# A change to a kernel

A Trainium2 kernel in Tile. Each change is traced through the code before it is run; then its result is given, and at the end why.

## The inputs

The reference program's inputs, by name, type and shape:

~~~text
x: float32 [8, 64, 64, 96]
L0_conv_in_proj_w: float32 [384, 96]
L0_conv_conv_w: float32 [192, 1, 3, 3]
L0_conv_conv_b: float32 [192]
L0_conv_x_proj_w: float32 [4, 38, 192]
L0_conv_dt_projs_w: float32 [4, 192, 6]
L0_conv_dt_projs_b: float32 [4, 192]
L0_conv_A_logs: float32 [768, 16]
L0_conv_Ds: float32 [768]
L0_conv_norm_g: float32 [192]
L0_conv_norm_b: float32 [192]
L0_conv_out_proj_w: float32 [96, 192]
L1_conv_in_proj_w: float32 [96, 384]
L1_conv_conv_w: float32 [192, 1, 3, 3]
L1_conv_conv_b: float32 [192]
L1_conv_x_proj_w: float32 [192, 38]
L1_conv_dt_proj_w: float32 [6, 192]
L1_conv_dt_proj_b: float32 [192]
L1_conv_A_log: float32 [192, 16]
L1_conv_D_skip: float32 [192]
L1_conv_out_proj_w: float32 [192, 96]
L1_conv_ln_g: float32 [192]
L1_conv_ln_b: float32 [192]
~~~

## The kernel

This version passes the check below. Parts that the changes do not touch are left out, as marked.

~~~python
import math
from contextlib import ExitStack, contextmanager
import concourse.bass as bass
import concourse.tile as tile
from concourse import mybir
from concourse._compat import with_exitstack
F32 = mybir.dt.float32
AF = mybir.ActivationFunctionType
ALU = mybir.AluOpType
PSUM = bass.MemoryType.PSUM
LATE = "in0", "in1", "cw0", "cw1", "cb0", "cb1", "spread", "pick"
NB, HH, WW, C = 8, 64, 64, 96
L = HH * WW
NH = 2
D = NH * C
N, R, K = 16, 6, 4
T = 1024
NT = L // T
MM = 512
SUB = T // MM
P = 128
Q = 4
GC = 32
GS = P // GC
# ... lines 25 to 31 stand in the diff
SETS = 4
AHEAD_BC = 4
PER = NG * NS
HEAD = 160
HN = K * HEAD
HEADS = HEAD, 40, 24, 16
OFFSETS = [2 * sum(HEADS[:i]) for i in range(len(HEADS))]
BLOCK = 2 * sum(HEADS)
HT = 2 * BLOCK
# ... lines 41 to 44 left out
def two_ss2d_layers(ctx: ExitStack, tc: tile.TileContext, t: dict, out: bass.AP):
    nc = tc.nc
    const = ctx.enter_context(tc.tile_pool(name="const", bufs=1))
    keep = ctx.enter_context(tc.tile_pool(name="keep", bufs=1))
    dram = ctx.enter_context(tc.tile_pool(name="dram", bufs=1, space=bass.MemoryType.DRAM))
    small = ctx.enter_context(tc.tile_pool(name="small", bufs=2))
    psum = psum_y = None
    @contextmanager
    def rotating(sums=2):
        nonlocal psum, psum_y
        with (
            tc.tile_pool(name="psum", bufs=2, space=PSUM) as psum,
            tc.tile_pool(name="psum_y", bufs=sums, space=PSUM) as psum_y,
# ... lines 58 to 93 left out
    for l in range(2):
        taps.append(const.tile([C + 1, NH, 9, C], F32, name=f"taps{l}"))
        nc.gpsimd.memset(taps[l][C:], 0.0)
        with tc.tile_pool(name="setup", bufs=1) as pool:
# ... lines 98 to 131 left out
            nc.tensor.matmul(got[name][:C, 0:1], w["group"], src, start=True, stop=True)
# ... lines 133 to 137 left out
        def tiny(out, src, func=AF.Identity, **more):
# ... lines 139 to 161 left out
        stages, got = group_norm_stages(st, bank)
        nc.scalar.preload_act_table_set("natural_log_exp_and_others")
        for stage in stages:
# ... lines 165 to 168 left out
    def padded(pool, name, first=True, rows=HH + 2):
# ... lines 170 to 193 left out
        def by_pe(r):
            ps = bank("ps_cv")
            for tap in range(9):
                nc.tensor.matmul(
                    ps[:C, :],
                    w[f"tap{l}"][:, tap, :],
                    tap_of(xn, r, step, tap),
                    start=tap == 0,
                    stop=tap == 8,
                )
            bias = w[f"cb{l}"][:, 0:1]
            at = slice(r * WW, (r + step) * WW)
            nc.scalar.activation(xc[:, 0, at], ps[:C, :], AF.Silu, bias=bias)
# ... lines 207 to 259 left out
        rows = T // WW
# ... lines 261 to 276 left out
        rows = T // WW
        at = xn[:, 1 + i * rows : 1 + (i + 1) * rows, 1 : 1 + WW]
        src = grid(x1T[:, i * T : (i + 1) * T])
        nc.vector.tensor_scalar(at, src, norm[0], norm[1], ALU.subtract, ALU.mult)
    def conv_second(x1T, st, xc, staged=None):
        with (
            tc.tile_pool(name="conv", bufs=1) as pool,
            tc.tile_pool(name="pmm", bufs=4, space=PSUM) as pmm,
            tc.tile_pool(name="ptap", bufs=1, space=PSUM) as ptap,
        ):
            bank = lambda name: pmm.tile([P, MM], F32, tag="mm", name=name)
# ... lines 288 to 303 left out
    def local(ap, by_column, start, n):
        if not by_column:
            return ap[:, start : start + n]
        cols = ap.rearrange("p (a b) -> p b a", b=T // HH)
        return cols[:, start // HH : (start + n) // HH, :]
# ... lines 309 to 311 left out
        far, far_col = xc_far[b]
        nc.sync.dma_start(far[:, h, at], v)
        rows = slice(at.start // WW, at.stop // WW)
# ... lines 315 to 320 left out
        t0 = unit["t0"]
        unit["u"] = upool.tile([C, NH, T], F32, name="u")
        src = xc_far[b][unit["column"]]
        nc.sync.dma_start(unit["u"], src[:, :, t0 : t0 + T])
    def skip_term(unit, h, y):
        t0 = unit["t0"]
        nc.scalar.mul(y[:, h, t0 : t0 + T], unit["u"][:, h, :], w["dsum0"][:, h : h + 1])
    def like(ap, by_column):
        return ap.rearrange("p (a b) -> p a b", b=HH) if by_column else ap
    def scan_parts(b):
        units, jobs, sets = [], [], []
        for k in range(K):
            order = range(NT) if k < 2 else range(NT - 1, -1, -1)
            for nth, i in enumerate(order):
# ... lines 335 to 337 left out
                for h in range(NH):
                    jobs.append(dict(unit=unit, h=h))
                    for g in range(NG):
                        group = dict(unit=unit, job=jobs[-1], h=h, g=g)
                        sets += [
                            dict(unit=unit, group=group, i=i, first=h == g == i == 0)
                            for i in range(NS)
                        ]
        if b >= 1:
            unit, more_jobs, more = short_parts(b - 1)
            units, jobs, sets = units + [unit], jobs + more_jobs, sets + more
        x_dbl = [dram.tile([2 * ROWS, L], F32, name=f"x_dbl{c}", bufs=2) for c in "rc"]
        return units, jobs, sets, x_dbl
    def short_parts(b):
        unit = dict(short=True, nth=None, n=HT, b=b)
        jobs, sets = [], []
        for h in range(NH):
            jobs.append(dict(unit=unit, h=h))
            for g in range(NG):
                group = dict(unit=unit, job=jobs[-1], h=h, g=g)
                sets.append(dict(unit=unit, group=group, i=0, first=False))
        return unit, jobs, sets
    def scan_rows(b, y, parts, plan, rows, beside):
# ... lines 361 to 366 stand in the diff
            tc.tile_pool(name="pacc", bufs=1, space=PSUM) as pacc,
            tc.tile_pool(name="pmisc", bufs=1, space=PSUM) as pmisc,
        ):
            units, jobs, sets, x_dbl = parts
            total = len(sets)
# ... lines 372 to 378 stand in the diff
                for n in range(-AHEAD, max(total + 4, max(plan, default=0) + 1)):
                    at = lambda i: sets[n + i] if 0 <= n + i < total else None
                    m, j = divmod(n + 1, PER)
                    if j == 0 and 0 <= m < len(jobs):
                        stages = []
                        if m + 2 < len(jobs):
                            prepare = short_ready if jobs[m + 2]["unit"]["short"] else ready_by_time
                            stages += prepare(x_dbl, jobs[m + 2], arena, pmisc)
                            unit = jobs[m + 2]["unit"]
                            if not unit["short"] and unit["k"] == 0:
                                h = jobs[m + 2]["h"]
                                stages.append((14, lambda u=unit, h=h: skip_term(u, h, y)))
                        if m // NH + 2 < len(units):
                            unit = units[m // NH + 2]
                            if m % NH == 0 and not unit["short"]:
                                stages.append((6, lambda u=unit: load_u(b, u)))
# ... lines 395 to 413 stand in the diff
                    read_out(at(-1), work)
                    early(at(2), work)
                    late = (n + 1) % NS == 0
                    if not late:
                        collect(at(-3), y, pacc)
                    for stage in plan.pop(n, []):
                        stage()
                    if late:
# ... lines 422 to 425 left out
    def place(i, k):
        start = k // 2 * BLOCK + OFFSETS[i] + k % 2 * HEADS[i]
        return slice(start, start + HEADS[i])
    def head_of(i, k):
        return slice(0, HEADS[i]) if k < 2 else slice(HEAD - HEADS[i], HEAD)
    def extend(ap):
        pairs = ap.rearrange("p (d a) -> p d a", d=2)
        for i in range(1, NS):
            for d in range(2):
                src = pairs[:, d, : 2 * HEAD].rearrange("p (k a) -> p k a", a=HEAD)
                dst = blocks(ap, i)[:, d, :].rearrange("p (k a) -> p k a", a=HEADS[i])
                nc.scalar.copy(dst, src[:, :, head_of(i, 2 * d)])
    def load_channels(rep, src):
        for s in range(GS):
            nc.sync.dma_start(rep[GC * s : GC * (s + 1)], src)
    def load_states(rep, src):
        for s in range(GS):
# ... lines 443 to 457 stand in the diff
    def replicate(s, x_dbl, loads):
        if s and s["group"]["h"] == 0 and s["group"]["g"] == 0 and not s["unit"]["short"]:
# ... lines 460 to 466 stand in the diff
    def replicate_short(s, c, loads):
        if s and s["unit"]["short"] and s["group"]["h"] == 0 and s["group"]["g"] == 0:
            unit = s["unit"]
            rep = loads.tile([P, T], F32, tag="bc_rep", name=f"{c}_rep", bufs=ring(s))
            unit[c, 0] = rep[:, :HT]
            at = R if c == "b" else R + N
# ... lines 473 to 478 stand in the diff
        src = x_dbl[k % 2][k // 2 * ROWS :, t0 : t0 + T]
        nc.sync.dma_start(unit["x_dbl"][: R + 1, :], src[: R + 1, :])
    def projection(x_dbl, unit, piece, pmisc):
        k, t0, col = unit["k"], unit["t0"], unit["column"]
        kept = x_dbl[k % 2]
        def product(s):
            at = slice(s * MM, (s + 1) * MM)
            unit["ps"] = pmisc.tile([P, MM], F32, tag="mm", name="ps_proj0")
            for hh in range(NH):
                nc.tensor.matmul(
                    unit["ps"][: 2 * ROWS, :],
                    w["wx0"][:, k % 2, hh, :],
                    local(unit["u"][:, hh, :], col, s * MM, MM),
# ... lines 492 to 494 left out
        def take(s):
            if s == 0:
                unit["x_dbl"] = piece.tile([2 * ROWS, T], F32, name="x_dbl0")
            nc.scalar.activation(
                unit["x_dbl"][:, s * MM : (s + 1) * MM],
                unit["ps"][: 2 * ROWS, :],
                AF.Identity,
                bias=w["one_rows"],
            )
            if s == SUB - 1:
                nc.sync.dma_start(kept[:, t0 : t0 + T], unit["x_dbl"])
        if k >= 2:
            return [(6, lambda: low_rows(x_dbl, unit, piece))]
        return [
            (2, lambda: product(0)),
            (3, lambda: take(0)),
            (3, lambda: product(1)),
            (4, lambda: take(1)),
# ... lines 513 to 528 stand in the diff
        halves = [slice(s * MM, (s + 1) * MM) for s in range(SUB)]
        def argument(s):
            job["ps"] = pmisc.tile([P, MM], F32, tag="mm", name="ps_dt0")
            nc.tensor.matmul(
                job["ps"][:C, :],
                w["dtw0"][:, k, h * C : (h + 1) * C],
                unit["x_dbl"][: R + 1, halves[s]],
                start=True,
                stop=True,
            )
        def parts(s):
            if s == 0:
                job["dt"] = piece.tile([C, T], F32, name="dt0")
                job["z"] = piece.tile([C, T], F32, name="z0")
            nc.scalar.activation(job["dt"][:, halves[s]], job["ps"][:C, :], AF.Relu)
            nc.scalar.activation(job["z"][:, halves[s]], job["ps"][:C, :], AF.Abs)
        def exponential():
            nc.scalar.activation(job["z"], job["z"], AF.Exp, scale=-1.0)
        def logarithm():
# ... lines 548 to 554 stand in the diff
        def sums():
            z, ln = job["z"], job["ln"]
            nc.vector.tensor_tensor(z, z, job["dtu"], ALU.add)
            nc.vector.tensor_tensor(ln, ln, z, ALU.add)
            nc.vector.tensor_tensor(ln, ln, job["dt"], ALU.add)
            job["dt"] = ln
        return [
            (0, lambda: argument(0)),
            (1, lambda: parts(0)),
            (1, lambda: argument(1)),
            (2, lambda: parts(1)),
            (3, exponential),
            (4, rounded),
            (5, rounding),
            (6, logarithm),
            (10, sums),
            (13, lambda: take_product(job)),
            (15, lambda: store_deltas(job)),
        ]
    def ready_by_time(x_dbl, job, arena, pmisc):
        unit, h = job["unit"], job["h"]
# ... lines 576 to 581 left out
        def argument(s):
            ps = pmisc.tile([P, MM], F32, tag="mm", name="ps_dt0")
            job["ps"] = ps[:, : BLOCKS * C].rearrange("p (j c) -> p j c", c=C)
            for j in range(BLOCKS):
                at = (s * BLOCKS + j) * P
                nc.tensor.matmul(
                    job["ps"][:, j, :],
                    unit["x_dbl"][: R + 1, at : at + P],
                    w["dtw0"][:, k, h * C : (h + 1) * C],
                    start=True,
                    stop=True,
                )
        def parts(s):
            if s == 0:
                job["z"], job["relu"] = term(0), term(1)
            nc.scalar.activation(of(s, "relu"), job["ps"], AF.Relu)
            nc.scalar.activation(of(s, "z"), job["ps"], AF.Abs)
        def exponential():
            nc.scalar.activation(job["z"], job["z"], AF.Exp, scale=-1.0)
        def rounded():
            job["e"] = term(2)
            nc.scalar.activation(job["e"], job["z"], AF.Identity, bias=1.0)
        def rounding():
            nc.scalar.activation(job["e"], job["e"], AF.Identity, bias=1.0, scale=-1.0)
        def logarithm():
# ... lines 607 to 610 left out
        def total(s):
            job["ps"] = pmisc.tile([P, MM], F32, tag="mm", name="ps_sp0")
            for j in range(BLOCKS):
                for i, name in enumerate(("z", "e", "ln", "relu")):
                    nc.tensor.matmul(
                        job["ps"][:C, j * P : (j + 1) * P],
                        job[name][:, s * BLOCKS + j, :],
                        w["whole_eye"],
                        is_transpose=True,
                        start=i == 0,
                        stop=i == 3,
# ... lines 622 to 647 stand in the diff
        def product(s):
            unit["ps"] = pmisc.tile([P, MM], F32, tag="mm", name="ps_short")
            at = halves[s]
            for hh in range(NH):
                nc.tensor.matmul(
                    unit["ps"][: R + 2 * N, : at.stop - at.start],
# ... lines 654 to 658 left out
        def take(s):
            if s == 0:
                unit["x_dbl"] = piece.tile([2 * ROWS, T], F32, name="x_dbl0")
            at, m = halves[s], R + 2 * N
            nc.scalar.copy(unit["x_dbl"][:m, at], unit["ps"][:m, : at.stop - at.start])
            if s == 1:
                unit["far"] = dram.tile([m, HT], F32, name="x_dbl1_short", bufs=2)
                nc.sync.dma_start(unit["far"], unit["x_dbl"][:m, :HT])
# ... lines 667 to 672 left out
    def short_ready(x_dbl, job, arena, pmisc):
        unit, h = job["unit"], job["h"]
        halves = [slice(d * BLOCK, (d + 1) * BLOCK) for d in range(2)]
        def bank(s, name):
            job["ps"] = pmisc.tile([P, MM], F32, tag="mm", name=name)
# ... lines 678 to 681 left out
        def argument(s):
            job["v"] = bank(s, "ps_dt1")
            lhs = w["dtw1"][:, 0, h * C : (h + 1) * C]
            nc.tensor.matmul(job["v"], lhs, unit["x_dbl"][:R, halves[s]], start=True, stop=True)
        def parts(s):
            if s == 0:
                job["dt"], job["z"] = tile_of("dt0"), tile_of("z0")
            bias = w["dtb1"][:, 0, h : h + 1]
            nc.scalar.activation(job["dt"][:, halves[s]], job["v"], AF.Relu, bias=bias)
            nc.scalar.activation(job["z"][:, halves[s]], job["v"], AF.Abs, bias=bias)
# ... lines 692 to 694 left out
            job["dtu"] = tile_of("dtu0")
# ... lines 696 to 703 left out
        def total(s):
            job["v"] = bank(s, "ps_sp1")
            for i, term in enumerate(("z", "dtu", "ln", "dt")):
                nc.tensor.matmul(
                    job["v"],
                    w["eye"],
                    job[term][:, halves[s]],
                    start=i == 0,
                    stop=i == 3,
                )
        def delta(s):
            nc.scalar.copy(job["ln"][:, halves[s]], job["v"])
        def product():
            nc.gpsimd.tensor_tensor(job["dtu"], job["ln"], xs[unit["b"]][:, h, :], ALU.mult)
# ... lines 718 to 723 left out
                job["cum"] = tile_of("dt0")
# ... lines 725 to 728 left out
        def lowest():
            extend(job["cum"])
            last = small.tile([C, NS * K], F32, name="last_short")
            for i in range(NS):
                for d in range(2):
# ... lines 734 to 737 left out
                    nc.scalar.activation(
# ... lines 739 to 741 left out
                        scale=w["least1"][:, h, i : i + 1],
# ... lines 743 to 746 left out
        def store():
# ... lines 748 to 752 left out
            for c in ("dt", "dtu", "cum"):
                job[f"{c}_far"] = dram.tile([C, HT], F32, name=f"{c}_short", bufs=3)
                nc.sync.dma_start(job[f"{c}_far"], job[c])
        return [
            (1, lambda: argument(0)),
            (2, lambda: parts(0)),
            (2, lambda: argument(1)),
            (3, lambda: parts(1)),
            (3, exponential),
            (4, logarithm),
            (4, rounded),
            (5, rounding),
            (6, lambda: total(0)),
            (7, lambda: delta(0)),
            (7, lambda: total(1)),
            (8, lambda: delta(1)),
            (8, lambda: running(1)),
            (8, lambda: again(0)),
            (9, product),
            (9, lambda: running(0)),
            (10, lowest),
            (11, store),
# ... lines 775 to 784 stand in the diff
            for i in range(NS):
                rate = w["a1"][:, column(s) + i :][:, :1]
                src = blocks(s["group"]["dt"], i)
                nc.scalar.activation(blocks(s["decay"], i), src, AF.Exp, scale=rate)
            return
        rate = s["unit"]["k"] * (D // GC * NS) + column(s)
        rate = w["a0"][:, rate : rate + 1]
        nc.scalar.activation(s["decay"], s["group"]["dt"], AF.Exp, scale=rate)
    def gate(s):
        if s and s["unit"]["short"]:
            for i in range(NS):
                rate = w["a1_half"][:, column(s) + i :][:, :1]
                cum = blocks(s["group"]["cum"], i)
                nc.scalar.activation(cum, cum, AF.Tanh, bias=half_log, scale=rate)
    def drive(s, short, pdrive):
        if s and s["i"] == 0 and s["unit"]["short"] == short:
            s["group"]["drive"] = pdrive.tile([P, T], F32, name="drive")[:, : s["unit"]["n"]]
            nc.scalar.copy(s["group"]["drive"], s["group"]["dtu"])
    def early(s, work):
        if s and by_gpsimd(s):
            s["buf"] = work.tile([P, T], F32, name="set", bufs=SETS)[:, : s["unit"]["n"]]
            b = s["unit"]["b", s["i"]]
            nc.gpsimd.tensor_tensor(s["buf"], s["group"]["dtu"], b, ALU.mult)
# ... lines 808 to 818 stand in the diff
                buf, s["group"]["cum"], 1.0, buf, ALU.add, ALU.mult
            )
            for d in (slice(0, BLOCK), slice(HT - 1, BLOCK - 1, -1)):
                nc.vector.tensor_tensor_scan(
                    buf[:, d], s["decay"][:, d], buf[:, d], 0.0, ALU.mult, ALU.add
                )
            return
        s["last"] = state[:, column(s) : column(s) + 1]
# ... lines 827 to 833 stand in the diff
        )
    def keep_state(s):
        if s and not s["unit"]["short"] and s["unit"]["nth"] < NT - 1:
            nc.scalar.copy(s["last"], s["buf"][:, edge(s["unit"])])
    def read_out(s, work):
        if s:
            s["out"] = work.tile([P, T], F32, name="out", bufs=4)[:, : s["unit"]["n"]]
            nc.gpsimd.tensor_tensor(s["out"], s["buf"], s["unit"]["c", s["i"]], ALU.mult)
    def collect(s, y, pacc):
        if not s:
            return
        unit, group = s["unit"], s["group"]
        h, g = group["h"], group["g"]
        if s["i"] == 0:
            group["acc"] = pacc.tile([P, MM], F32, name="acc0")
        if unit["short"]:
            for k in range(K):
                for i in range(NS):
                    nc.tensor.matmul(
                        group["acc"][GC * k : GC * (k + 1), head_of(i, k)],
# ... lines 854 to 857 left out
                        skip_group_check=True,
# ... lines 859 to 861 left out
        parts = [(group["acc"][GC * a : GC * (a + 1), :n], a * n) for a in range(Q)]
# ... lines 863 to 872 left out
        for acc, at in parts:
# ... lines 874 to 884 left out
        unit, h, g = s["unit"], s["group"]["h"], s["group"]["g"]
# ... lines 886 to 902 left out
    def conv_beside(plan, pmisc, pool, edged, l, src, far, norm, starts, ends=None):
        rows = MM // WW
# ... lines 905 to 922 left out
                job["ps"] = pmisc.tile([P, MM], F32, tag="mm", name="ps_conv")
# ... lines 924 to 939 left out
        def store(job, c, h):
# ... lines 941 to 951 left out
            full, part = divmod(HEAD, HH)
            at = slice(c * rows, (c + 1) * rows)
            dst = segment(1)[:, : full * HH].rearrange("p (a b) -> p a b", b=HH)
            nc.scalar.copy(dst[:, :, at], by_col[:, :full, :])
            dst = segment(3)[:, part:].rearrange("p (a b) -> p a b", b=HH)
# ... lines 957 to 962 left out
        for c in range(L // MM):
            put(max(starts[2 * c][0] - 8, -1), load, c)
            put(max(starts[2 * c][0] - 4, 1), normalize, c)
            for h in range(NH):
                job = {}
                step, counts, wait = starts[2 * c + h]
                first = 0
                for n in counts:
                    put(step, products, job, c, h, first, n)
                    first += n
                    step += 1
                assert first == 9
                put(step, curve, job)
                put(step + wait, product, job)
                put(step + wait + 1, store, job, c, h)
        if ends is not None:
            for h in range(NH):
                put(step + wait + 2 + h, extend, ends[:, h, :])
    def windows(first, n, b):
        found = []
# ... lines 983 to 997 stand in the diff
            plan = {}
            edged = pool.tile([C + 1, MM // WW + 2, WW + 2], F32, name="edged")
            nc.gpsimd.memset(edged[:C], 0.0)
            nc.gpsimd.memset(edged[C:], 1.0)
            if b >= 1:
                xc1_far[b - 1] = dram.tile([C, NH, L], F32, name="xc1_far", bufs=2)
                xs[b - 1] = pool.tile([C, NH, HT], F32, name="x_short")
                conv_beside(
                    plan, pmisc, pool, edged, 1, x1[b - 1], xc1_far[b - 1], norm1[b - 1],
                    windows(0, 16, b), xs[b - 1],
                )
            if b + 1 < NB:
                far_maps(b + 1)
                conv_beside(
                    plan, pmisc, pool, edged, 0, t["x"][b + 1], b + 1, norm0[b + 1],
# ... lines 1013 to 1016 left out
    def states_rep(x_dbl, n, piece):
        far = dram.tile(list(x_dbl.shape), F32, name="x_dbl1_far")
        nc.sync.dma_start(far, x_dbl)
        reps = []
        for c, at in (("b", R), ("c", R + N)):
            reps.append(piece.tile([P, NS, n], F32, name=f"{c}_rep1"))
# ... lines 1023 to 1025 left out
    def segments(ap):
        by_col = ap.rearrange("p (a b) -> p b a", b=WW)
        full, part = divmod(HEAD, HH)
# ... lines 1029 to 1036 left out
    def scan_last(b, xc):
        unit, jobs, sets = short_parts(b)
        unit["ring"] = 4
        with (
            tc.tile_pool(name="piece", bufs=1) as piece,
            tc.tile_pool(name="loads", bufs=2) as loads,
            tc.tile_pool(name="work", bufs=2) as work,
        ):
            xs[b] = piece.tile([C, NH, HT], F32, name="x_short")
            for h in range(NH):
                for k, at, src in segments(xc[:, h, :]):
                    dst = xs[b][:, h, place(0, k)][:, at]
                    nc.vector.tensor_copy(shaped(dst, src), src)
                extend(xs[b][:, h, :])
            with tc.tile_pool(name="pmisc", bufs=4, space=PSUM) as pmisc:
                for _, stage in short_projection(None, unit, piece, pmisc):
                    stage()
                arena = piece.tile([P, 4 * T], F32, name="arena")
                for job in jobs:
                    for _, stage in short_ready(None, job, arena, pmisc):
                        stage()
                for h in range(NH):
                    for i in range(NT):
                        at = xc[:, h, i * T : (i + 1) * T]
                        nc.vector.tensor_scalar(
                            at, at, w["dsum1"][:, h : h + 1], None, ALU.mult
                        )
            with (
                tc.tile_pool(name="pslot", bufs=2, space=PSUM) as pslot,
                tc.tile_pool(name="pdrive", bufs=1, space=PSUM) as pdrive,
                tc.tile_pool(name="pacc", bufs=2, space=PSUM) as pacc,
                tc.manual_schedule(),
            ):
# ... lines 1070 to 1079 stand in the diff
                    collect(at(-2), xc, pacc)
                    add_sums(at(-3), xc)
    def add_sums(s, y):
        if not s:
            return
        h, g = s["group"]["h"], s["group"]["g"]
        for k, at, dst in segments(y[GC * g : GC * (g + 1), h, :]):
            part = shaped(s["group"]["acc"][GC * k : GC * (k + 1), at], dst)
            nc.vector.scalar_tensor_tensor(dst, part, 0.5, dst, ALU.mult, ALU.add)
    def scan_phase(l, xc, y):
        with tc.tile_pool(name="piece", bufs=1) as piece, tc.tile_pool(
            name="work", bufs=NS
        ) as work:
            load_late(piece, "spread")
            jobs = []
            for k in range(K):
                order = range(NT) if k < 2 else range(NT - 1, -1, -1)
                for nth, i in enumerate(order):
                    for h in range(NH):
                        jobs.append(dict(k=k, nth=nth, t0=i * T, h=h))
# ... lines 1100 to 1107 left out
    def prepare(l, xc, jobs, n, states, piece):
        job = jobs[n]
        k, nth, t0, h = job["k"], job["nth"], job["t0"], job["h"]
        first, last = nth == 0, nth == NT - 1
# ... lines 1112 to 1116 left out
                states["cum"] = piece.tile([C, NH], F32, name="cstate")
# ... lines 1118 to 1120 left out
            ps = psum.tile([P, T], F32, tag="ps", name="ps_proj")
# ... lines 1122 to 1130 left out
            x_dbl = piece.tile([m, T], F32, name="x_dbl", bufs=1)
# ... lines 1132 to 1136 left out
        ps = psum.tile([P, T], F32, tag="ps", name="ps_dt")
# ... lines 1138 to 1147 left out
        dtu = piece.tile([C, T], F32, name="dtu")
# ... lines 1149 to 1153 left out
        nc.scalar.activation(z, z, AF.Exp, scale=-1.0)
# ... lines 1155 to 1157 left out
        nc.scalar.activation(z, ln, AF.Exp, scale=-1.0)
# ... lines 1159 to 1169 left out
            cum = piece.tile([C, T], F32, name="cum")
# ... lines 1171 to 1182 left out
    def ordered(ap, job):
        return ap[:, ::-1] if job["backward"] else ap
# ... lines 1185 to 1187 left out
        rep = psum.tile([P, T], F32, tag="ps", name="ps_rep")
# ... lines 1189 to 1198 left out
        col = (job["h"] * NG + g) * NS
        rates = [w[f"a{l}"][:, job["kw"] * (D // GC * NS) + col + i :][:, :1] for i in range(NS)]
        decay, hidden = ([work.tile([P, T], F32, name=x) for _ in range(NS)] for x in "dh")
        rep = spread(job["dt"], g)
        for i in range(NS):
            nc.scalar.activation(decay[i], rep, AF.Exp, scale=rates[i])
        rep = spread(job["cum"], g)
        for i in range(NS):
            nc.scalar.activation(hidden[i], rep, AF.Sigmoid, bias=log_eps, scale=rates[i])
        rep = spread(job["dtu"], g)
# ... lines 1209 to 1234 left out
    def out_phase(*streams, plan=None, brief=None):
        with (
            tc.tile_pool(name="final", bufs=1) as pool,
            tc.tile_pool(name="pmm", bufs=2, space=PSUM) as pmm,
            tc.tile_pool(name="pvar", bufs=2, space=PSUM) as pvar,
            tc.tile_pool(name="pz", bufs=2, space=PSUM) as pz,
            tc.tile_pool(name="prow", bufs=1, space=PSUM) as prow,
# ... lines 1242 to 1266 left out
                ps = pmm.tile([P, MM], F32, tag="mm", name="ps_zb")
# ... lines 1268 to 1293 left out
                    ps = pz.tile([P, MM], F32, name="ps_z")
# ... lines 1295 to 1382 left out
    def finish_second(norm, y, chunk, dst):
        def done(i, ps, x):
            nc.vector.tensor_tensor(x, ps, x, ALU.add)
            return lambda: nc.scalar.dma_start(dst[:, i * MM : (i + 1) * MM], x)
# ... lines 1387 to 1395 left out
    def first_norm(b, bank):
        st = stats_tile()
        with tc.tile_pool(name="stats", bufs=2) as pool:
            for i in range(L // MM):
                piece = pool.tile([C, MM], F32, name="x_st")
                nc.sync.dma_start(piece, t["x"][b][:, i * MM : (i + 1) * MM])
                chunk_stats(st, i, piece)
        return group_norm(st, bank)
    def first_deltas(b, load, pool, bank):
# ... lines 1405 to 1412 stand in the diff
        with tc.tile_pool(name="pfirst", bufs=2, space=PSUM) as pfirst:
            bank = lambda name: pfirst.tile([P, MM], F32, tag="mm", name=name)
            with tc.tile_pool(name="map0", bufs=1, side="right") as pool0:
                xc = pool0.tile([C, NH, L], F32, name="xc0")
                with tc.tile_pool(name="first", bufs=1) as pool:
                    norm0[0] = conv_first(t["x"][0], xc, pool, bank)
                def load(unit):
                    unit["u"] = upool.tile([C, NH, T], F32, name="u")
                    t0 = unit["t0"]
                    nc.sync.dma_start(unit["u"], xc[:, :, t0 : t0 + T])
                with tc.tile_pool(name="before", bufs=1) as pool:
                    parts, stages = first_deltas(0, load, pool, pfirst)
                    for stage in stages:
                        stage()
                    far_maps(0)
                    for h in range(NH):
                        for i in range(NT):
                            at = slice(i * T, (i + 1) * T)
# ... lines 1431 to 1440 left out
    def short_sum(b, pool, brief, put):
        y1 = pool.tile([C, NH, L], F32, tag="map", name="y1")
        ys = brief.tile([C, NH, HN], F32, name="ys")
        rows = T // WW
        full, part = divmod(HEAD, HH)
# ... lines 1446 to 1472 left out
        def load_sums(h, g):
            dst = ys[GC * g : GC * (g + 1), h, :].rearrange("c (k a) -> c k a", a=HEAD)
# ... lines 1475 to 1488 left out
    def planner():
        plan = {}
        def put(step, stage, *args):
            plan.setdefault(step, []).append(lambda: stage(*args))
        return plan, put
    def between(b, y):
        st = stats_tile()
        with (
            tc.tile_pool(name="before", bufs=1, side="right") as before,
            tc.tile_pool(name="xs", bufs=1) as xpool,
            tc.tile_pool(name="behind", bufs=1) as pool,
        ):
            plan, put = planner()
            streams = [finish_first(b, y, st, xpool)]
            if b >= 1:
                streams.append(second_of(b - 1, pool, before, xpool, put))
            found = {}
            def beside(pmm):
# ... lines 1507 to 1514 stand in the diff
                put(24, nc.scalar.preload_act_table_set, "natural_log_exp_and_others")
                for step, stage in zip((17, 18, 19, 20, 21, 24), stages, strict=True):
                    put(step, stage)
                if b + 2 < NB:
                    ahead = stats_tile()
                    pieces = []
                    def piece(i):
                        pieces.append(before.tile([C, MM], F32, name="x_st", bufs=3))
# ... lines 1523 to 1526 left out
                    stages, found[0] = group_norm_stages(ahead, bank)
                    for step, stage in zip((13, 14, 15, 16, 17, 18), stages, strict=True):
                        put(step, stage)
                return plan
            out_phase(*streams, plan=beside, brief=before)
            for kind, norm, image in ((1, norm1, b), (0, norm0, b + 2)):
                if kind in found:
                    norm[image] = tuple(found[kind][x] for x in ("gm", "r", "shift"))
        return found["parts"]
    def finish(b, y):
        st = stats_tile()
        found = {}
        with tc.tile_pool(name="x1T", bufs=1, side="right") as pool1:
            x1T = pool1.tile([C, L], F32, name="x1T")
            with (
                tc.tile_pool(name="maps", bufs=1) as maps,
                tc.tile_pool(name="last", bufs=1, side="right") as last,
            ):
                late_conv(1, last)
                xn = padded(last, "xn1")
                with tc.tile_pool(name="behind", bufs=1) as pool:
# ... lines 1548 to 1558 left out
                        bank = lambda name: pmm.tile([P, MM], F32, tag="mm", name=name)
# ... lines 1560 to 1572 left out
    def general_second(b):
        with tc.tile_pool(name="x1T", bufs=1) as pool1:
# ... lines 1575 to 1583 left out
            for h in range(NH):
                nc.vector.tensor_scalar(
                    y[:, h, :], xc[:, h, :], w["dsum1"][:, h : h + 1], None, ALU.mult
# ... lines 1587 to 1590 left out
    w["least1"] = const.tile([C, NH, NS], F32, name="least1")
    with tc.tile_pool(name="setup", bufs=1) as pool:
        rates = pool.tile([C, NH, N], F32, name="rates")
        nc.sync.dma_start(rates, t["a1_rows"])
        nc.scalar.activation(rates, rates, AF.Exp)
        by_set = rates.rearrange("p h (i s) -> p h i s", s=GS)
        nc.vector.tensor_reduce(w["least1"], by_set, mybir.AxisListType.X, ALU.min)
    worst = const.tile([C, 1], F32, name="worst")
# ... lines 1599 to 1604 stand in the diff
            for b in range(NB):
                y = keep.tile([C, NH, L], F32, name="map")
                with (
                    tc.tile_pool(name="rows", bufs=1) as rows,
                    tc.tile_pool(name="beside", bufs=1) as pool,
                ):
                    scan_rows(b, y, parts, beside(b, pool), rows, pool)
                if b + 1 < NB:
                    parts = between(b, y)
    finish(NB - 1, y)
    with rotating():
        ps = psum.tile([P, T], F32, tag="ps", name="ps_flag")
        nc.tensor.matmul(ps[:1, :C], worst, w["eye"], start=True, stop=True)
# ... lines 1618 to 1694 left out
~~~

## The check

Each version is built for the chip and then run in the instruction-level simulator with its race detector on. The run must end, and the outputs must be finite and agree with the reference within bounds. A version can fail by a data race, a semaphore race, a deadlock, NaN or inf, wrong values, a read of memory that it has not written, or a refusal by the build. The simulator fills memory that was never written with NaN and refuses most reads of bytes that still belong to an earlier tile. Tile gives a tile its slot at its first write; tiles of one tag take their slots in the order in which the code first writes them, while other ready work may be reordered; a deadlock over slots is found when the kernel is built.

## Change 1, to the kernel above

~~~diff
--- before.py
+++ after.py
@@ -25,7 +25,12 @@
 NG = C // GC
 NS = N // GS
 BLOCKS = MM // P
-HALF = 2 * (T // P) * C
+HALF = T // 2
+RB = P // 2
+NR = HALF // RB
+PARTS = 4
+BY_PE = 1
+RING = 2 * NS
 ROWS = R + 1 + 2 * N
 PE_ROWS = 40
 AHEAD = 5
@@ -361,6 +366,7 @@
         with (
             tc.tile_pool(name="loads", bufs=2, side="right") as loads,
             tc.tile_pool(name="piece", bufs=1) as piece,
+            tc.tile_pool(name="diagonals", bufs=1) as diagonals,
             tc.tile_pool(name="work", bufs=2) as work,
             tc.tile_pool(name="pslot", bufs=2, space=PSUM) as pslot,
             tc.tile_pool(name="pdrive", bufs=1, space=PSUM) as pdrive,
@@ -372,7 +378,7 @@
             plan = plan(pmisc)
             with tc.manual_schedule():
                 state = None
-                arena = piece.tile([P, 4 * T], F32, name="arena")
+                arena = piece.tile([P, 5 * T], F32, name="arena")
                 plan.setdefault(-1, []).insert(0, lambda: low_rows(x_dbl, units[1], rows))
                 for h in range(NH):
                     plan.setdefault(h, []).append(lambda h=h: skip_term(units[0], h, y))
@@ -395,19 +401,29 @@
                             if m % NH == 1:
                                 project = short_projection if unit["short"] else projection
                                 stages += project(x_dbl, unit, rows, pmisc)
+                        if m + 1 < len(jobs) and m > 0 and not jobs[m + 1]["unit"]["short"]:
+                            first = 8 + m % NH if m + 2 < K * NT * NH or len(jobs) == K * NT * NH else 4
+                            steps = (first, first + 1, first + 1, first + 2)
+                            stages += zip(steps, turning(jobs[m + 1], pmisc))
                         for step, stage in stages:
                             plan.setdefault(n + step, []).append(stage)
-                    fetch(at(AHEAD), False, loads)
-                    fetch(at(2), True, loads)
+                    fetch(at(AHEAD), ("dt",), False, loads)
+                    fetch(at(AHEAD - 1), ("dtu",), False, loads)
+                    fetch(at(2), ("dt", "dtu", "cum"), True, loads)
                     replicate(at(AHEAD_BC), x_dbl, loads)
+                    spread_diagonal(at(2 * PER), x_dbl)
+                    head = sets[0] if n == -AHEAD else at(2 * NS - 1)
+                    load_diagonal(head, range(1), diagonals)
+                    load_diagonal(at(NS - 1), range(1, PARTS), diagonals)
                     replicate_short(at(AHEAD_BC), "b", loads)
                     replicate_short(at(AHEAD_BC - 1), "c", loads)
                     if at(0) and at(0)["unit"]["nth"] == 0 and at(0)["first"]:
                         state = piece.tile([P, D // GC * NS], F32, name="state0", bufs=2)
                     advance_set(at(0), state, work)
                     keep_state(at(-1))
-                    fill(at(1), pslot)
-                    drive(at(2), False, pdrive)
+                    product_by_pe(at(1), pslot)
+                    fill(at(1), pslot, work)
+                    drive(at(1), False, pdrive)
                     drive(at(1), True, pdrive)
                     release(at(-4), y, beside)
                     gate(at(1))
@@ -443,15 +459,15 @@
             part = src[s : s + 1].broadcast_to([GC, *src.shape[1:]])
             nc.sync.dma_start(rep[GC * s : GC * (s + 1)], part)
     def ring(s):
-        return s["unit"].get("ring", 2 * NS + 1)
-    def fetch(s, short, loads):
+        return s["unit"].get("ring", RING)
+    def fetch(s, names, short, loads):
         if s and s["i"] == 0 and s["unit"]["short"] == short:
             group, n = s["group"], s["unit"]["n"]
-            for c in ("dt", "dtu", "cum") if short else ("dt", "dtu"):
-                if c == "cum":
-                    rep = loads.tile([P, T], F32, tag="bc_rep", name="cum_rep", bufs=ring(s))
+            for c in names:
+                if short and c != "dt":
+                    rep = loads.tile([P, T], F32, tag="bc_rep", name=f"{c}_rep", bufs=ring(s))
                 else:
-                    rep = loads.tile([P, T], F32, name=f"{c}_rep")
+                    rep = loads.tile([P, T], F32, name=f"{c}_rep", bufs=2 if c == "dt" else 1)
                 group[c] = rep[:, :n]
                 src = group["job"][f"{c}_far"][GC * group["g"] :, :][:GC, :]
                 load_channels(group[c], src)
@@ -460,7 +476,9 @@
             unit = s["unit"]
             rows = x_dbl[unit["k"] % 2][unit["k"] // 2 * ROWS :, unit["t0"] : unit["t0"] + T]
             for c, at in (("b", R + 1), ("c", R + 1 + N)):
-                rep = loads.tile([P, T], F32, tag="bc_rep", name=f"{c}_rep", bufs=2 * NS + 1)
+                if c == "b" and by_pe(s):
+                    continue
+                rep = loads.tile([P, T], F32, tag="bc_rep", name=f"{c}_rep", bufs=RING)
                 src = rows[at + GS * s["i"] :, :][:GS, :]
                 load_states(rep, src)
                 unit[c, s["i"]] = rep
@@ -473,6 +491,69 @@
             for i in range(NS):
                 src = blocks(unit["far"][at + GS * i :, :][:GS, :], i)
                 load_states(blocks(unit[c, 0], i), src)
+    def spread_diagonal(s, x_dbl):
+        if not s or s["unit"]["short"] or not s["first"]:
+            return
+        unit = s["unit"]
+        far = unit["diagonal"] = diagonal_far[(unit["k"] * NT + unit["nth"]) % 2]
+        whole = far[:]
+        row = unit["k"] // 2 * ROWS + R + 1 + GS * BY_PE
+        for i in range(GS):
+            dst = bass.AP(
+                tensor=whole.tensor,
+                offset=whole.offset + i * RB,
+                ap=[[2 * NR * GS * RB + 1, RB], [GS * RB, 2 * NR], [1, 1]],
+            )
+            src = x_dbl[unit["k"] % 2][row + i, unit["t0"] : unit["t0"] + T]
+            nc.sync.dma_start(dst, src.rearrange("(b r) -> r b", r=RB).unsqueeze(2))
+    def load_diagonal(s, parts, diagonals):
+        if not s or s["unit"]["short"] or not s["first"]:
+            return
+        n = NR // PARTS
+        for i in parts:
+            part = diagonals.tile([P, n, GS, RB], F32, name="diagonal", bufs=PARTS + 1)
+            for h in range(2):
+                src = s["unit"]["diagonal"][:, NR * h + i * n : NR * h + (i + 1) * n]
+                nc.sync.dma_start(part[RB * h : RB * (h + 1)], src)
+            s["unit"]["diagonal", i] = part
+    def product_by_pe(s, pslot):
+        if not s or not by_pe(s):
+            return
+        group, n = s["group"], NR // PARTS
+        s["drive"] = pslot.tile([P, T], F32, name="decay")
+        turned, at = group["job"]["turned"], slice(GC * group["g"], GC * (group["g"] + 1))
+        for b in range(NR):
+            for i in range(GS):
+                for h in range(2):
+                    rows = slice(RB * h, RB * (h + 1))
+                    start = HALF * h + RB * b
+                    nc.tensor.matmul(
+                        s["drive"][GC * i : GC * (i + 1), start : start + RB],
+                        turned[rows, b, at],
+                        s["unit"]["diagonal", b // n][rows, b % n, i, :],
+                        start=True,
+                        stop=True,
+                        skip_group_check=True,
+                    )
+    def turning(job, pmisc):
+        def turn(s):
+            if s == 0:
+                job["turned"] = upool.tile([P, NR, C], F32, name="turned")
+            ps = pmisc.tile([P, MM], F32, tag="mm", name="ps_turn")
+            job["v"] = ps[:, : NR // 2 * C].rearrange("p (b c) -> p b c", c=C)
+            src = job["dtu"].rearrange("c (b q) -> c b q", b=NR)
+            for b in range(NR // 2):
+                nc.tensor.matmul(
+                    job["v"][:, b, :],
+                    src[:, s * (NR // 2) + b, :],
+                    w["eye"],
+                    is_transpose=True,
+                    start=True,
+                    stop=True,
+                )
+        def take(s):
+            nc.scalar.copy(job["turned"][:, s * (NR // 2) : (s + 1) * (NR // 2), :], job["v"])
+        return [lambda: turn(0), lambda: take(0), lambda: turn(1), lambda: take(1)]
     def low_rows(x_dbl, unit, piece):
         k, t0 = unit["k"], unit["t0"]
         unit["x_dbl"] = piece.tile([2 * ROWS, T], F32, name="x_dbl0")
@@ -513,16 +594,24 @@
         ]
     def take_product(job):
         col = job["unit"]["column"]
-        nc.gpsimd.tensor_tensor(
-            like(job["dtu"], col),
-            like(job["dt"], col),
-            local(job["unit"]["u"][:, job["h"], :], col, 0, T),
-            ALU.mult,
-        )
+        u = local(job["unit"]["u"][:, job["h"], :], col, 0, T)
+        if col:
+            u = u.rearrange("c (h b) r -> c h b r", h=2)
+        else:
+            u = in_turn(u)
+        nc.gpsimd.tensor_tensor(turned_view(job["dtu"]), in_turn(job["dt"]), u, ALU.mult)
+    def in_turn(ap):
+        return ap.rearrange("c (h b r) -> c h b r", h=2, b=NR)
+    def turned_view(ap):
+        return ap.rearrange("c (b h r) -> c h b r", h=2, b=NR)
     def store_deltas(job):
         for c in ("dt", "dtu"):
-            job[f"{c}_far"] = dram.tile([C, T], F32, name=f"{c}_far", bufs=3)
-            nc.sync.dma_start(job[f"{c}_far"], job[c])
+            far = job[f"{c}_far"] = dram.tile([C, T], F32, name=f"{c}_far", bufs=3)
+            if c == "dt":
+                nc.sync.dma_start(far, job[c])
+            else:
+                for i in range(2):
+                    nc.sync.dma_start(in_turn(far)[:, i], turned_view(job[c])[:, i])
     def ready_first(x_dbl, job, piece, pmisc):
         unit, h = job["unit"], job["h"]
         k, t0, col = unit["k"], unit["t0"], unit["column"]
@@ -548,7 +637,7 @@
             job["ln"] = piece.tile([C, T], F32, name="ln0")
             nc.scalar.activation(job["ln"], job["z"], AF.Ln, bias=1.0)
         def rounded():
-            job["dtu"] = piece.tile([C, T], F32, name="dtu0")
+            job["dtu"] = piece.tile([C, T], F32, name="dtu0", bufs=2)
             nc.scalar.activation(job["dtu"], job["z"], AF.Identity, bias=1.0)
         def rounding():
             nc.scalar.activation(job["dtu"], job["dtu"], AF.Identity, bias=1.0, scale=-1.0)
@@ -622,26 +711,27 @@
                     )
         def delta(s):
             if s == 0:
-                job["dt"] = arena[:C, 3 * T :]
+                job["dt"] = arena[:C, 3 * T : 4 * T]
             nc.scalar.copy(job["dt"][:, s * MM : (s + 1) * MM], job["ps"][:C, :])
         def product():
-            job["dtu"] = arena[:C, HALF : HALF + T]
+            job["dtu"] = arena[:C, 4 * T :]
             take_product(job)
+        late, last = 1 - h, unit["k"] == K - 1 and unit["nth"] == NT - 1 and h == NH - 1
         return [
-            (0, lambda: argument(0)),
-            (1, lambda: parts(0)),
-            (1, lambda: argument(1)),
-            (2, lambda: parts(1)),
-            (3, exponential),
-            (5, rounded),
-            (6, rounding),
-            (7 if h == 0 else 6, logarithm),
-            (10, lambda: total(0)),
-            (11, lambda: delta(0)),
-            (11, lambda: total(1)),
-            (12, lambda: delta(1)),
-            (13, product),
-            (14, lambda: store_deltas(job)),
+            (late, lambda: argument(0)),
+            (1 + late, lambda: parts(0)),
+            (1 + late, lambda: argument(1)),
+            (2 + late, lambda: parts(1)),
+            (3 + late, exponential),
+            (4 + late, rounded),
+            (5 + late, rounding),
+            (6 + late, logarithm),
+            (11 - late, lambda: total(0)),
+            (12 - late, lambda: delta(0)),
+            (12 - late, lambda: total(1)),
+            (13 - late, lambda: delta(1)),
+            (14 - late, product),
+            (15 - late - last, lambda: store_deltas(job)),
         ]
     def short_projection(x_dbl, unit, piece, pmisc):
         halves = [slice(d * BLOCK, (d + 1) * BLOCK) for d in range(2)]
@@ -775,10 +865,18 @@
         ]
     def column(s):
         return (s["group"]["h"] * NG + s["group"]["g"]) * NS + s["i"]
+    def by_pe(s):
+        return s["i"] == BY_PE and not s["unit"]["short"]
     def by_gpsimd(s):
-        return s["i"] == NS - 1
-    def fill(s, pslot):
+        return s["i"] == 0 and s["group"]["g"] != 1 and not s["unit"]["short"]
+    def fill(s, pslot, work):
         if not s:
+            return
+        if by_pe(s):
+            s["decay"] = work.tile([P, T], F32, name="decay_far", bufs=1)
+            rate = s["unit"]["k"] * (D // GC * NS) + column(s)
+            rate = w["a0"][:, rate : rate + 1]
+            nc.scalar.activation(s["decay"], s["group"]["dt"], AF.Exp, scale=rate)
             return
         s["decay"] = pslot.tile([P, T], F32, name="decay")[:, : s["unit"]["n"]]
         if s["unit"]["short"]:
@@ -808,11 +906,15 @@
     def advance_set(s, state, work):
         if not s:
             return
-        unit = s["unit"]
+        unit, source = s["unit"], s.get("buf")
         if not by_gpsimd(s):
             s["buf"] = work.tile([P, T], F32, name="set", bufs=SETS)[:, : unit["n"]]
-            b = unit["b", s["i"]]
-            nc.vector.tensor_tensor(s["buf"], s["group"]["drive"], b, ALU.mult)
+            if by_pe(s):
+                source = s["drive"]
+            else:
+                b = unit["b", s["i"]]
+                nc.vector.tensor_tensor(s["buf"], s["group"]["drive"], b, ALU.mult)
+                source = s["buf"]
         if unit["short"]:
             buf = s["buf"]
             nc.vector.scalar_tensor_tensor(
@@ -827,7 +929,7 @@
         nc.vector.tensor_tensor_scan(
             ordered(s["buf"], unit),
             ordered(s["decay"], unit),
-            ordered(s["buf"], unit),
+            ordered(source, unit),
             0.0 if unit["nth"] == 0 else s["last"],
             ALU.mult,
             ALU.add,
@@ -983,15 +1085,11 @@
         last = K * NT * NH - (0 if b >= 1 else NH)
         for m in range(first, first + n):
             at = m * PER - 1
-            unit = m // NH + 2
-            projects = m % NH == 1 and (unit < K // 2 * NT or b >= 1 and unit == K * NT)
             assert m < last
             if b >= 1 and m + NH >= K * NT * NH:
                 found.append((at + 10, (3, 3, 3), 1))
-            elif projects:
-                found.append((at + 5, (3, 3, 3), 1))
             else:
-                found.append((at + 3, (3, 2, 2, 2), 2))
+                found.append((at + 3 + m % NH, (3, 3, 3), 1))
         return found
     def beside(b, pool):
         def make(pmisc):
@@ -1070,10 +1168,10 @@
                 for n in range(-4, len(sets) + 4):
                     at = lambda i: sets[n + i] if 0 <= n + i < len(sets) else None
                     replicate_short(at(AHEAD_BC), "b", loads)
-                    fetch(at(2), True, loads)
+                    fetch(at(2), ("dt", "dtu", "cum"), True, loads)
                     replicate_short(at(AHEAD_BC - 1), "c", loads)
                     advance_set(at(0), None, work)
-                    fill(at(1), pslot)
+                    fill(at(1), pslot, None)
                     drive(at(1), True, pdrive)
                     gate(at(1))
                     read_out(at(-1), work)
@@ -1405,8 +1503,10 @@
         units, jobs, sets, x_dbl = parts = scan_parts(b)
         stages = [(0, lambda i=i: load(units[i])) for i in range(2)]
         stages += projection(x_dbl, units[0], pool, bank)
+        stages.append((0, lambda: spread_diagonal(sets[0], x_dbl)))
         for job in jobs[:NH]:
             stages += ready_first(x_dbl, job, pool, bank)
+            stages += [(0, stage) for stage in turning(job, bank)]
         stages += projection(x_dbl, units[1], pool, bank)
         return parts, [stage for _, stage in stages]
     def begin():
@@ -1507,8 +1607,10 @@
                 bank = lambda name: pmm.tile([P, MM], F32, tag="mm", name=name)
                 load = lambda unit: load_u(b + 1, unit)
                 found["parts"], stages = first_deltas(b + 1, load, before, pmm)
-                steps = (0, 0) + (1, 2, 2, 3) + (4, 5, 5, 6, 6, 7, 7, 6, 8, 9, 9)
-                steps += (8, 9, 9, 10, 10, 11, 12, 14, 15, 16, 16) + (11, 12, 12, 13)
+                steps = (0, 0) + (1, 2, 2, 3) + (4,) + (4, 5, 5, 6, 6, 7, 7, 6, 8, 9, 9)
+                steps += (22, 23, 23, 24)
+                steps += (8, 9, 9, 10, 10, 11, 12, 14, 15, 16, 16) + (24, 25, 25, 26)
+                steps += (11, 12, 12, 13)
                 for step, stage in zip(steps, stages, strict=True):
                     put(step, stage)
                 stages, found[1] = group_norm_stages(st, bank)
@@ -1599,6 +1701,12 @@
     nc.vector.memset(worst, 2.0 * GONE)
     x1 = dram.tile([NB, C, L], F32, name="x1")
     xc_far, xc1_far, ys_far, xs, norm0, norm1 = ({} for _ in range(6))
+    diagonal_far = [dram.tile([RB, 2 * NR, GS, RB], F32, name=f"diagonal{i}") for i in range(2)]
+    with tc.tile_pool(name="setup", bufs=1) as pool:
+        zero = pool.tile([RB, 2 * NR, GS, RB], F32, name="zero")
+        nc.gpsimd.memset(zero, 0.0)
+        for far in diagonal_far:
+            nc.sync.dma_start(far, zero)
     with tc.tile_pool(name="u", bufs=2) as upool:
         parts = begin()
         with tc.manual_schedule():
~~~

### Trace

1. Hunks, in order.
   - Constants: `HALF` goes from 1536 to 512. New are `RB`=64, `NR`=8, `PARTS`=4, `BY_PE`=1, `RING`=8.
   - `scan_rows`: a `diagonals` pool, a 5T arena, turning stages, split fetches, diagonal stages, and `drive` at +1.
   - `fetch`: `dtu_rep` gets one buffer. Short `dtu` joins `bc_rep`, and set 1 loads no b.
   - New functions: `spread_diagonal`, `load_diagonal`, `product_by_pe`, `turning`.
   - `take_product` and `store_deltas` use a permuted `dtu`; `dtu0` gets two buffers.
   - Timing tables change in `ready_by_time`, `windows` and `between`.
   - `by_gpsimd` is now i=0 with g≠1; `fill` and `advance_set` gain a PE branch.
   - `diagonal_far` is created and zeroed.

2. Time layout. `turned_view` reads `dtu` as (b h r), so block b holds q=64h+r for t=512h+64b+r. `turn` transposes 96x128 blocks, giving `turned[64h+r, b, c]`. `store_deltas` undoes the order with `in_turn(far)[:, i]`, one h at a time, so `dtu_far` is in natural time. For a column unit, `local` gives [C,16,64], and `(h b) r` with h=2 gives b=8, r=64, matching. Each GpSimd operand has three free dims, all in SBUF.

3. Diagonal addresses. The tile row is 16·4·64=4096 elements, so the step 4097 gives (r, b, i, r). The largest index is 63·4097+15·256+3·64=262143, the last of 64·4096. The source row is `R+1+4` for BY_PE=1, the B rows of set 1. Source block b of 16 covers t=64b+r, and `NR * h + i * n` picks h=0 as blocks 0–7. All other elements come from the `zero` DMA. Each product is therefore dtu·B plus zeros, with finite operands.

4. Is the row present before the spread? Unit u is projected at block m=2u-3, step 24u-37, and stored at +4, step 24u-33. The spread comes at `at(2 * PER)`, step 24u-24. Unit 0 is spread in `first_deltas` after its projection; unit 1 at n=0. For k≥2 both row groups were stored by the k<2 units. Parity alternates, and unit u-1's last load is at step 24(u-1)-3, before unit u+1 spreads at 24u. The hand-built AP keeps `whole.tensor`, and the accesses come in the right program order. How the tracker files such an AP is not printed.

5. Diagonal tiles: part 0 loads at 24u-7 (unit 0 at n=-5), parts 1–3 at 24u-3. The first use is set 24u+1 at step 24u. The last use is set 24u+21 at step 24u+20. The next part 0 at 24u+17 takes the fifth buffer, and the next parts 1–3 at 24u+21 find released slots.

6. PE writes. Could row tiles 0 and 64 meet in one bank? `start = HALF * h + RB * b` puts h=0 in columns 0–511 and h=1 in 512–1023, two different 2 KiB banks. The Trainium skill (PSUM page) says that different row tiles cannot access one bank at the same time, and this obeys it. Each region gets one `start=True` matmul, so cleared bits harm no accumulation. K=64, 32 output partitions at 32i and 64 columns are within limits. The PSUM count stays 4+2+1+1=8 banks.

7. Scan operands. For set 1, `source = s["drive"]` is PSUM and the decay is `decay_far` in SBUF. For others the decay is PSUM and the source SBUF. That keeps one PSUM tensor input per VectorE instruction, as the PSUM page requires. `decay_far` with one buffer is written at s-1, read at s, and next written three steps later.

8. `bc_rep` in the main loop. Seven tiles per unit in eight slots: at 24u+20 `b0` was last read by `early` at 24u+18, so six old tiles are live and new b0, c0 fill eight. At 24u+21 c1 needs old c0, whose `read_out` of set 24u+20 is in the same step, later in code. Is that a cycle? That read needs only set 24u+20's buffer and old c0, so it can go ahead while the DMA waits. At +22 b2 and c2 wait for old c1 and b2; +23 is alike. All of these reads are independent of the new loads.

9. Short rings. In `scan_last` ring 4 holds b, c, dtu0, cum0. dtu1 waits for `drive` of set 0, which needs dtu0 and the free `pdrive`. cum1 waits for `advance_set(0)`, which needs b, drive0, decay0 and cum0. Each later pair repeats this. A strict rotation would hand out b's slot, but the old ring of 4 (b, c, six cum) would not have built that way; slots come from a free pool. In `scan_rows`, b and c at 380 and 381, then dtu0 and cum0 at 382, take the slot that unit 15 leaves free and slots freed by unit 15.

10. `dtu_rep`, one buffer: group G is last read by `drive` at step 4G-1, and the next load is at 4G. `early` for set 4G+4 comes at 4G+2, after it. `pdrive` is refilled after `advance_set(at(0))` of the old group's last set. `set` buffers: `early` runs two sets ahead in four slots, with release through `read_out`.

11. The arena's `dtu`: job m+1's product lands at block m step 1 or 2 and its store follows at 2 or 3. Turning runs at 8–11, and the next product at 13 or 14. For m=30, job 31's product and store are both at step 2, in that list order, and turning is at 4–6. `turned` has two buffers; jobs 0 and 1 are turned beforehand and `m > 0` starts with job 2. Lines 576–581 define `term` and are left out, so whether they use `HALF` cannot be told.

12. The single `mm` bank. Even m: arguments 1–3, convolution 3–7, turn 8–10, totals 10–12. Odd m: arguments 0–2, projection 2–4, convolution 4–8, turn 9–11, totals 11–13. At shared steps the new matmul may stand before the old tile's copy (total(0) before take(1)). The copy needs only matmuls already issued on PE, so PE waits and no cycle closes. No convolution group is cut by another tile's first write: products are 3–5 or 4–6. The late windows at 10–12 meet short stages whose totals end at 8.

13. `between`: stages are 2+4+1+11+4+11+4+4=41 and steps 2+4+1+11+4+11+4+4=41, so `strict=True` holds. Turning of job 0 at 22–24 needs `dtu0` to outlive job 1's `rounded` at 12; two buffers give that. At step 24 job 0's take is put before job 1's turn. Steps 25 and 26 exceed the old top of 24; the consumer in `out_phase` is left out.

14. Space: +4096 arena, +10240 diagonals, +6144 turned, +4096 decay_far, -4096 dtu, -4096 bc, so +16384 bytes. The total cannot be formed from the printed lines.

15. Weighing: no printed line yields a fault. The riskiest new access is the two-row-tile write into one PSUM tile, closed by `start = HALF * h + RB * b`. Remaining doubt is space, the hand-built AP, and steps past 24. The forecast is a pass.

Verdict before the run: it passes the check (chance of passing: 69 in 100).

### Result

The version passed the check. It also gave the right result on a Trainium2 chip.

## Why change 1 passed

A near version deadlocked:

~~~text
DeadlockException: Deadlock detected!
Tile dtu0_16995 (needed by I-16996, InstActivation from kernel.py::637) is waiting for a slot of tag 'dtu0' (without tag= or offset=, a tile's tag is its name) of pool 'before' (bufs=1); all of that tag's slots are held by dtu0_16873.
Tile ps_z_17031 (needed by I-17032, InstMatmult from kernel.py::1390) is waiting for a slot of tag 'ps_z' (without tag= or offset=, a tile's tag is its name) of pool 'pz' (bufs=2); all of that tag's slots are held by ps_z_17005, ps_z_17007.
If the tiles on a line above must be live at the same time, raise bufs= for their tag or give some of them another tag.
  line 1794, in kernel: with tile.TileContext(nc) as tc:
~~~

From that version to this one (the hunks that bear on the fault; 4 others are left out):

~~~diff
--- before.py
+++ after.py
@@ -634,5 +638,5 @@
             nc.scalar.activation(job["ln"], job["z"], AF.Ln, bias=1.0)
         def rounded():
-            job["dtu"] = piece.tile([C, T], F32, name="dtu0")
+            job["dtu"] = piece.tile([C, T], F32, name="dtu0", bufs=2)
             nc.scalar.activation(job["dtu"], job["z"], AF.Identity, bias=1.0)
         def rounding():
~~~

The place nearest to breaking is `dtu0` in `first_deltas`. Both jobs write `job["dtu"]` in pool `before`, and `turning(job, bank)` now reads job 0's tile late: the new steps `22, 23, 23, 24` follow job 1's `rounded`, placed at step 11 by `(8, 9, 9, 10, 10, 11, 12, ...)`. Job 1's first write therefore comes, in code order, before job 0's last read. With one buffer that write waits for a slot that only the later transposes can free.

The near version had `name="dtu0"` without `bufs=2`. Its message says so: `dtu0_16995`, needed by an InstActivation, waits on a tag with `bufs=1` held by `dtu0_16873`. The `ps_z` line shows a matmul waiting for banks held by two earlier tiles; that this is the rest of the same cycle is likely, since the message does not name the pair. In this version `bufs=2` gives job 1 its own slot.

The rule that fits the message and the code: a slot is freed only after its tile's last use, read or write. The near build made no program, so the differing lines that are left out above were not tested by that run.

The trace in hindsight. Step 13's "two buffers give that" decides the risk that the near version shows; step 15 instead named the two-row-tile PSUM write as riskiest, which `start = HALF * h + RB * b` does close. Step 13 recounts in its 41 stages, its 41 steps and the turning of job 0 at 22 to 24.

Step 13 is false in one number: job 1's `rounded` is the sixth entry of `(8, 9, 9, 10, 10, 11, 12, ...)`, so it is at 11, and 12 is `rounding`; the order against 22 to 24 stays the same. Step 11's "turning is at 4–6" for m=30 holds only for b of 1 or more; for b=0 there are 32 jobs, so `first` is 8 and turning is at 8 to 10, still after the store.

Open doubts settled by the pass: space (step 14), the hand-built AP (step 4), steps 25 and 26 (step 13). Step 11 left `term` open, and step 9 rested on an inference about the slot pool.

To carry over. When a change adds a late reader of a tile whose tag is written again by the next job, compare the step of that read with the step of the next first write, and check that `bufs` covers both.
